# A change to a kernel

A Trainium2 kernel in raw Bass. Each change is traced through the code before it is run; then its result is given, and at the end why.

## The inputs

From the reference program:

~~~python
kernel_name = 'mk_flamingo_gated_d1_seqx_r2_c4f081'
~~~

The reference program's inputs, by name, type and shape:

~~~text
x: float32 [8, 100, 1024]
ctx_512: float32 [8, 722, 256]
g_xattn: float32 [1]
g_ffn: float32 [1]
L0_xattn_Wq: float32 [1024, 1024]
L0_xattn_Wkv_expand: float32 [2048, 256]
L0_xattn_Wout: float32 [1024, 1024]
L0_ffn_w1: float32 [4096, 1024]
L0_ffn_w2: float32 [1024, 4096]
~~~

## The kernel

This version passes the check below. Parts that the changes do not touch are left out, as marked.

~~~python
from contextlib import ExitStack
import concourse.bass as bass
from concourse import mybir
F32 = mybir.dt.float32
BF16 = mybir.dt.bfloat16
F8 = mybir.dt.float8e4
F16 = mybir.dt.float16
I16 = mybir.dt.int16
I32 = mybir.dt.int32
ALU = mybir.AluOpType
ACT = mybir.ActivationFunctionType
AX = mybir.AxisListType
P = 128
B, S, H = 8, 100, 1024
L = 256
HD = 64
F = 4096
N = B * S
HALF = N // 2
HB = B // 2
KC = H // P
LC = L // P
FC = F // P
LN_EPS = 1e-5
Q_EPS = 1e-5
Q_MAX = 127.0
BIG = 3.0e38
TINY = 1e-30
EXPONENT = 0x7F800000
TOP = 2.0 ** 14
XN_SCALE = 2.0 ** 10
NSTAGE = 4
NTILE = FC
NWI = 5
NJOB = 2 * KC
NGROUP = 4 * KC
TT = -(-N // P)
REST = N - (TT - 1) * P
NG = P // REST
NPAIR = 4
HW = FC * P // NPAIR
LAST_PAIR = NPAIR * (TT - 1)
WORK = 4 * H
CUT = 3 * P
SIDE = [slice(0, CUT), slice(CUT, N)]
WIDE = N - CUT
def flamingo_layer(nc, x_tok, x_t, ctx_t, wq, wkv, wv, wout, w1, w2, g_attn, g_ffn, out_t):
    with ExitStack() as ctx:
        def sb(name, shape, dt):
            return ctx.enter_context(nc.sbuf_tensor(name, shape, dt))
        def sem(name):
            return ctx.enter_context(nc.semaphore(name))
        def sems(names):
            return [sem(name) for name in names.split()]
        region_x = sb("region_x", [P, KC * N], F32)
# ... lines 56 to 66 left out
        region_w2 = sb("region_w2", [P, B * H], F32)
# ... lines 68 to 82 left out
        NSM = 4
# ... lines 84 to 87 left out
        NY = 4
# ... lines 89 to 92 left out
        stage = sb("stage", [P, NSTAGE, H], F32)
        region_i = sb("region_i", [P, NWI * H], I16)
        wint = region_i[:].rearrange("p (r m) -> p r m", r=NWI)
        hint = wint[:, 2:4]
        region_d = sb("region_d", [P, 2 * P + H // 2], F32)
        diag = region_d[:, 0:2 * P].rearrange("p (r m) -> p r m", r=2)
        hb = [region_c[:, c * H // 2:(c + 1) * H // 2].bitcast(BF16) for c in range(3)]\
            + [region_d[:, 2 * P:].bitcast(BF16)]
        peaks = region_d[:, 0:2 * P].rearrange("p (r m) -> p r m", r=2)
        peaks_b = region_d[:, 0:P // 2].bitcast(BF16)
        ones_b = region_d[:, 2 * P:2 * P + P // 2].bitcast(BF16)
        ident = sb("ident", [P, P], F32)
        ident_b = sb("ident_b", [P, P], BF16)
        ones = sb("ones", [P, P], F32)
        region_m = sb("region_m", [P, HB * S // 2], F32)
        mask = region_m[0:S, :].bitcast(BF16).rearrange("p (b k) -> p b k", b=HB)
        bn2 = sb("bn2", [P, B, 2, 6], F32)
        mv2 = sb("mv2", [P, B, 2], F32)
        bn, mv = bn2[0:S], mv2[0:S]
# ... lines 112 to 128 left out
        wg = sb("wg", [P, NJOB + 2], F32)
        ws = sb("ws", [P, NJOB + 1], F32)
        wi = sb("wi", [P, NJOB + 1], F32)
        pair = [ctx.enter_context(nc.psum_tensor(f"pair{i}", [P, 1024], F32)) for i in range(2)]
        bank = [p[:, i * 512:(i + 1) * 512] for p in pair for i in range(2)]
        bank += [ctx.enter_context(nc.psum_tensor(f"bank{i}", [P, 512], F32))[:, 0:512] for i in range(4, 8)]
# ... lines 135 to 138 left out
        y_out = [sem(f"y_out{r}") for r in range(NY)]
        wq_in = [sem(f"wq_in{r}") for r in range(2)]
        wkv_in = [sem(f"wkv_in{r}") for r in range(2)]
        wout_in = [sem(f"wout_in{r}") for r in range(3)]
        stage_in = [sem(f"stage_in{r}") for r in range(NSTAGE)]
        consts_made, dve_own, pool_own, act_own, gate_done = sems("consts_made dve_own pool_own act_own gate_done")
        ln1_act, ln1_var, ln1_sd, ln1_ready, x_normed = sems("ln1_act ln1_var ln1_sd ln1_ready x_normed")
        x_normed_pool, tr1_done, xn_hi, xn_lo = sems("x_normed_pool tr1_done xn_hi xn_lo")
        wv_in, v_ws, peaks_made, peak_found, ws_done = sems("wv_in v_ws peaks_made peak_found ws_done")
        w_hi, w_lo = sems("w_hi w_lo")
        proj_done, qk_out, v_out, scores_done, min_done = sems("proj_done qk_out v_out scores_done min_done")
        exp_done, rcp_done, normed, p_turned, pT_out, pv_done = sems("exp_done rcp_done normed p_turned pT_out pv_done")
        attn_out, attn_lo = sems("attn_out attn_lo")
        abs_done, mag_done, sums_done, tot_done, scale_done, w_int = sems("abs_done mag_done sums_done tot_done scale_done w_int")
        w_quant, w_sign = sems("w_quant w_sign")
        o_done, x2_out, x2_turned, mean_done, xc_done = sems("o_done x2_out x2_turned mean_done xc_done")
        ln2_var, ln2_root, k_done, xi_done, xb_done = sems("ln2_var ln2_root k_done xi_done xb_done")
        turned, turn_out, d_done, d6_in, same_made = sems("turned turn_out d_done d6_in same_made")
        hq_in = [sem(f"hq_in{c}") for c in range(NPAIR)]
        f1_done, h_done, parts_made, parts_in, s_done = sems("f1_done h_done parts_made parts_in s_done")
        h_int, hb_dve, hb_act, e_diag, e_done, e_out = sems("h_int hb_dve hb_act e_diag e_done e_out")
        f2_done, y_scaled, y_added = sems("f2_done y_scaled y_added")
        MEAN_SLOT = 14
        SUM_W1 = (0, "S", 0)
        MAX_V = (NJOB, "M", 0)
        job_slot = {4 * (c - 2): c for c in range(2, KC)} | {9 + 2 * o: KC + o for o in range(KC)}
        slot_units = {-2: [(0, "K", 0), (0, "K", 1), (0, "V", 0), (0, "V", 1), (1, "K", 0), (1, "K", 1),
                           (1, "V", 0), (1, "V", 1), (0, "M", 0)],
                      -1: [(0, "Q", 0), (1, "M", 0), (0, "Q", 1)]}
        for c in range(1, KC):
            s = 4 * (c - 1)
            slot_units[s] = [(c, "K", 0), (c, "K", 1)] if c > 1 else []
            slot_units[s + 1] = [(c, "Q", 0)]
            slot_units[s + 2] = [(c, "Q", 1)]
            slot_units[s + 3] = [(c, "V", 0), (c, "V", 1)] if c > 1 else []
        slot_units[MEAN_SLOT].append(SUM_W1)
        slot_units[4 * (KC - 1)] = slot_units.pop(4 * (KC - 1) - 2)
        slot_units[4 * (KC - 1) - 2] = slot_units.pop(4 * (KC - 1) - 3)
        slot_units[3] = [MAX_V] + slot_units[3]
        for s, job in job_slot.items():
            units = slot_units.get(s + 1, [])
            lead = [u for u in units[:1] if u[1] == "K"]
            slot_units[s + 1] = lead + [(job, "M", 0)] + units[len(lead):]
        part_of_q = {}
        for c in range(1, KC):
            s = 4 * (c - 1)
            part_of_q[s, (c, "Q", 0)] = range(2)
            if c < KC - 1:
                part_of_q[s + 1, (c, "Q", 0)] = range(2, KC)
                part_of_q[s + 1, (c, "Q", 1)] = range(1)
                part_of_q[s + 2, (c, "Q", 1)] = range(1, KC)
            else:
                part_of_q[s + 1, (c, "Q", 0)] = range(2, 5)
                part_of_q[s + 2, (c, "Q", 0)] = range(5, KC)
        unit_order = [u for s in sorted(slot_units) for u in slot_units[s]]
        NUMBER = {u: n for n, u in enumerate(unit_order)}
        begun = []
        for s in sorted(slot_units):
            begun += [u for u in slot_units[s] if u not in begun]
            begun += [u for (at, u), ks in part_of_q.items() if at == s and u not in begun]
        BANK = {u: n % 3 for n, u in enumerate(begun)}
        LAST_IN = dict(zip(begun[3:], begun))
        reader = {"K": qk_out, "Q": qk_out, "V": v_out, "S": scale_done, "M": peak_found}
        COPIED = {u: sum(reader[v[1]] is reader[u[1]] for v in unit_order[:n + 1]) for n, u in enumerate(unit_order)}
        HEAD_START = {29: (0, KC - 2), 30: (1, KC - 1), 31: (2, KC - 1)}
        def unit_copied(e, unit):
            e.wait_ge(reader[unit[1]], COPIED[unit])
        def projected(e, unit):
            e.wait_ge(proj_done, NUMBER[unit] + 1)
        ORDER = [0, 1] + [job_slot[t] for t in sorted(job_slot)]
        AT = {job: n for n, job in enumerate(ORDER)}
        EVEN = S // 16 * 16
        SUMMED = [0, 2, 4]
        OWN = [slice(1, HB, 2), slice(HB + 1, B)]
        NSUMMED = [2, 3]
        def x_loaded(e, b):
            e.wait_ge(x_in[b], 16)
            e.wait_ge(x_rest_in[b // HB], 16)
        def job_data(job):
            if job < KC:
                return wq_raw[:, job % 2], wq_p[:, job % 2], wq_in[job % 2], 16 * (job // 2 + 1)
            o = job - KC
            return wout_raw[:, o % 3], wout_p[:, :, o], wout_in[o % 3], 16 * (o // 3 + 1)
        NT = 4 * NTILE
        FIRST_ROUND = MEAN_SLOT + 1
        FFN_SLOT = 47
        def slot_of(n):
            p, k = divmod(n, NTILE)
            if p == 2:
                return 28 + k // 2 if k < 4 else 26 + k if k < 8 else 34 + (k - 8) * 10 // 24
            if p == 3:
                return FFN_SLOT - 2 + k // 2 if k < NSTAGE else FFN_SLOT + (k - NSTAGE) * 24 // 28
            return (2 * k // 5, FIRST_ROUND + 2 * k // 5)[p]
        LOADS = (0, NTILE, 2 * NTILE - NSTAGE, 3 * NTILE - NSTAGE)
        def load_of(n):
            p, k = divmod(n, NTILE)
            return LOADS[p] + k - (NSTAGE if p % 2 else 0)
        def tile_of(k):
            return (k - NSTAGE) % NTILE
# ... lines 238 to 240 left out
        LAST_SLOT = slot_of(NT - 1)
        def tiles_rounded(s):
            return [n // (2 * NTILE) * NTILE + n % NTILE for n in tiles_of.get(s, []) if n // NTILE % 2]
        def stage_tile(n):
            return stage[:, load_of(n) % NSTAGE, :]
        def stage_wait(e, n):
            e.wait_ge(stage_in[load_of(n) % NSTAGE], 16 * (load_of(n) // NSTAGE + 1))
        def abs_by_dve(t):
            return t % 2 == 1 and slot_of(t // NTILE * NTILE + t) < NGROUP
        def measured(e, t):
            e.wait_ge(mag_done if abs_by_dve(t) else abs_done, sum(abs_by_dve(v) == abs_by_dve(t) for v in range(t + 1)))
        def stage_free(e, n):
            load = load_of(n) - NSTAGE
            if load < 0:
                return
            w, i = divmod(load, 2 * NTILE - NSTAGE)
            if i < NTILE - NSTAGE:
                measured(e, w * NTILE + i)
            else:
                e.wait_ge(w_int, w * NTILE + i - (NTILE - NSTAGE) + 1)
        def by_dve(t):
            return t % 2 == 0
        def quantised(e, t):
            e.wait_ge(w_quant if by_dve(t) else w_sign, sum(by_dve(v) == by_dve(t) for v in range(t + 1)))
        def quantised_to(e, last):
            quantised(e, last)
            quantised(e, max(t for t in range(last) if by_dve(t) != by_dve(last)))
        def all_quantised(e, w):
            quantised_to(e, NTILE * (w + 1) - 1)
        def int_slot(t):
            return t % 4 if t < NTILE else (0, 1, 4)[t % 3]
        def quantised_tile(t):
            w, k = divmod(t, NTILE)
            i = tile_of(k)
            return w1_q[:, i] if w == 0 else w2_q[:, i // 4, i % 4 * KC:(i % 4 + 1) * KC]
        AT_OUTPUT_PE = {8: [("x2", 0)], 9: [("x2", 1)], 10: [("x2", 2)], 12: [("xq", 0)], 13: [("xq", 1)],
                        14: [("xq", 2)]}
        AT_OUTPUT_DVE = {8: [("stats", 0)], 9: [("stats", 1), ("absmax", 0)],
# ... lines 279 to 281 left out
        AT_OUTPUT_ACT = {38: [("centre", 0)], 39: [("centre", 1)], 40: [("round", 0), ("centre", 2)],
                         41: [("round", 1)], 42: [("round", 2), ("xq", 0)], 43: [("xq", 1), ("xq", 2)]}
        TURN_X2 = {4 * n - 11: n for n in range(3, TT)}
        TURN_XQ = {4 * n - 6: n for n in range(3, TT)}
        SPREAD_E = {0: (0, 1), 1: (2,), 2: (3,), 3: (4,), 4: (5,), 5: (6,)}
        USE = {("xq", n): n for n in range(TT)}
        TURN_H = {FFN_SLOT + 4 * t + 8: t for t in range(TT)}
        def hq_parts(t):
            if t == TT - 1:
                return [(slice(g * REST, (g + 1) * REST), g, slice(WIDE - REST, WIDE)) for g in range(NG)]
            a = t * P - SIDE[t // 3].start
            return [(slice(0, P), 0, slice(a, a + P))]
        def h_moved(e, t, c):
            e.wait_ge(hq_in[c], 16 * sum(len(hq_parts(v)) for v in range(t + 1) if c < chunks(v)))
        def turn_bank(*use):
            return bank[6 + USE[use] % 2].bitcast(BF16)
        def turn_read(e, *use):
            e.wait_ge(turn_out, USE[use] + 1)
        def was_turned(e, *use):
            e.wait_ge(turned, USE[use] + 1)
        def tokens(n):
            return min(P, N - n * P)
        def ln2_rows(n):
            a = 0 if n < 3 else 1
            return xc_rows[a][:, n % 2], xi_rows[a][:, n % 2], xb_rows[a][:, n % 2]
        def turned_to_sign(i):
            return tiles_rounded(FFN_SLOT + i - 3) if i else []
        LATE = [t for s in range(FFN_SLOT + LAST_PAIR - 2, LAST_SLOT + 1) for t in tiles_rounded(s)]
        def out_bank(u):
            return bank[u % 4]
        def chunks(t):
            return NPAIR if t < TT - 1 else 1
        def by_act(c):
            return c % 2 == 1
        def hb_made(e, t, c):
            e.wait_ge(hb_act if by_act(c) else hb_dve, 2 * t + c // 2 + 1)
        block = ctx.enter_context(nc.Block())
        @block.sync
        def _(sp):
            def load_wq(c):
                if c >= 2:
                    sp.wait_ge(w_lo, AT[c - 2] + 1)
                sp.dma_start(wq_raw[:, c % 2], wq[c]).then_inc(wq_in[c % 2], 16)
            def load_wkv(c):
                if c >= 2:
                    projected(sp, (c - 2, "V", 1))
                sp.dma_start(wkv_sb[:, c % 2], wkv[c]).then_inc(wkv_in[c % 2], 16)
            def load_wout(o):
                if o >= 3:
                    sp.wait_ge(w_lo, AT[KC + o - 3] + 1)
                sp.dma_start(wout_raw[:, o % 3], wout[o]).then_inc(wout_in[o % 3], 16)
            def load_x(half):
                bs = slice(half * HB, (half + 1) * HB)
                sp.dma_start(x_rows[EVEN:S, bs, :], x_tok[bs, EVEN:S, :].rearrange("b t f -> t b f"))\
                    .then_inc(x_rest_in[half], 16)
                for b in range(half * HB, (half + 1) * HB):
                    sp.dma_start(x_rows[0:EVEN, b, :], x_tok[b, 0:EVEN, :]).then_inc(x_in[b], 16)
            def load_tile(n):
                p, k = divmod(n, NTILE)
                if p % 2 and k < NSTAGE:
                    return
                stage_free(sp, n)
                sp.dma_start(stage_tile(n), (w1, w2)[p // 2][tile_of(k) if p % 2 else k])\
                    .then_inc(stage_in[load_of(n) % NSTAGE], 16)
            def turn_h(t):
                was_turned(sp, "xq", 2 if t < 3 else TT - 1)
                for c in range(chunks(t)):
                    hb_made(sp, t, c)
                    for rows, g, where in hq_parts(t):
                        blocks = slice((c + g) * KC, (c + g + 1) * KC)
                        sp.dma_start_transpose(hq[t > 2][:, blocks, where], hb[c][rows, :]).then_inc(hq_in[c], 16)
# ... lines 353 to 400 left out
        def _(pool):
            pool.memset(ident[:], 0.0).then_inc(pool_own, 1)
            pool.memset(ident_b[:], 0.0).then_inc(pool_own, 1)
            pool.memset(mask, 0.0).then_inc(pool_own, 1)
            pool.memset(minus_half[:], -0.5).then_inc(pool_own, 1)
            pool.memset(ones_b, 1.0).then_inc(pool_own, 1)
            pool.memset(ones[:], 1.0).then_inc(consts_made, 1)
            pool.wait_ge(pool_own, 5)
# ... lines 409 to 427 left out
            def inverse_root(n):
                pool.wait_ge(ln2_var, n + 1)
                w = tokens(n)
                nc.gpsimd.tensor_tensor(row[0:w, 2, n:n + 1], row[0:w, 0, n:n + 1], minus_half[0:w, 0:1], ALU.pow)\
                    .then_inc(ln2_root, 1)
            def round_h(t):
                pool.wait_ge(s_done, t + 1)
                for c in range(chunks(t)):
                    if t == 0 and c == 0:
                        all_quantised(pool, 0)
                    if c % 2 == 0 and 2 * t + c // 2:
                        pool.wait_ge(hb_dve, 2 * t + c // 2)
                    if c % 2 == 1 and 2 * t + c // 2:
                        pool.wait_ge(hb_act, 2 * t + c // 2)
                    nc.gpsimd.tensor_scalar(hint[:, c % 2], h_rows[:, t % 2, c, :], row[:, 8, t:t + 1], 0.0,
                                            ALU.mult, ALU.add).then_inc(h_int, 1)
            def ln1_norm(half):
                pool.wait_ge(ln1_ready, half + 1)
                for b in range(half * HB + 1, (half + 1) * HB, 2):
                    nc.gpsimd.tensor_scalar(x_rows[:, b, :], x_rows[:, b, :], tiny[:, 2, b:b + 1], tiny[:, 6, b:b + 1],
                                            ALU.mult, ALU.add).then_inc(x_normed_pool, 1)
# ... lines 449 to 469 left out
        def _(act):
            def root(dst, src):
                return nc.scalar.activation(dst, src, ACT.Sqrt)
# ... lines 473 to 484 left out
            def ln1_root(half):
                act.wait_ge(ln1_var, half + 1)
                root(tiny[:, 1, half * HB:(half + 1) * HB], tiny[:, 0, half * HB:(half + 1) * HB]).then_inc(ln1_sd, 1)
            def copy_xn(m):
                half, c = divmod(m, KC)
                act.wait_ge(tr1_done, m + 1)
                nc.scalar.copy(xn_T[:, 0, c, half * HALF:(half + 1) * HALF], bank[3 + m % 5][:, 0:HALF])\
                    .then_inc(xn_hi, 1)
            def split_hi(job):
                raw, pair, _, _ = job_data(job)
                act.wait_ge(ws_done, AT[job] + 1)
                if 2 <= job < KC:
                    projected(act, (job - 2, "Q", 1))
                nc.scalar.activation(pair[:, 0], raw, ACT.Copy, scale=ws[:, job:job + 1]).then_inc(w_hi, 1)
            def copy_unit(c, kind, half):
                projected(act, (c, kind, half))
                if c >= 2:
                    act.wait_ge(scores_done, 4 * (c - 1))
                src = bank[BANK[c, kind, half]][:, 0:HALF]
                t = slice(half * HALF, (half + 1) * HALF)
                if kind == "K":
                    nc.scalar.copy(k_T[:, c % 2, t], src).then_inc(qk_out, 1)
                else:
                    nc.scalar.activation(q_T[:, c % 2, t], src, ACT.Copy, scale=wi[:, c:c + 1]).then_inc(qk_out, 1)
            def copy_v(c, half):
                projected(act, (c, "V", half))
                nc.scalar.copy(v_rows[:, c % 2, half * HB:(half + 1) * HB, :],
                               bank[BANK[c, "V", half]][0:S, :].rearrange("p (b f) -> p b f", b=HB))\
                    .then_inc(v_out, 1)
            def sign_tile(t):
                act.wait_ge(w_int, t + 1)
                nc.scalar.activation(quantised_tile(t), wint[:, int_slot(t), :].rearrange("p (k m) -> p k m", k=KC),
                                     ACT.Sign, saturate=False).then_inc(w_sign, 1)
            def abs_tile(n):
                p, i = divmod(n, NTILE)
                stage_wait(act, n)
                if n == 2 * NTILE:
                    all_quantised(act, 0)
                t = p // 2 * NTILE + i
                before = [v for v in range(t) if not abs_by_dve(v)]
                if before:
                    measured(act, before[-1])
                nc.scalar.activation(wint[:, 0, :].bitcast(BF16), stage_tile(n), ACT.Abs, accum_out=wsum[:, p // 2, i:i + 1]).then_inc(abs_done, 1)
# ... lines 528 to 552 left out
            for s in range(NGROUP + 3):
# ... lines 554 to 570 left out
                if 2 <= s < NGROUP + 2:
# ... lines 572 to 574 left out
                        act.wait_ge(pv_done, g - 1)
                    nc.scalar.copy(pT[:, g % 2, :], bank[5 + g % 2][0:S, 0:HALF]).then_inc(pT_out, 1)
                if 4 <= s < NGROUP + 3 and s % 2 == 0:
                    q = (s - 4) // 2
                    act.wait_ge(pv_done, 2 * q + 2)
                    if q == 0:
                        act.wait_ge(v_ws, 1)
                    nc.scalar.activation(attn_T[:, 0, q // 2, (q % 2) * HALF:(q % 2 + 1) * HALF], bank[7][:, 0:HALF],
                                         ACT.Copy, scale=ws[:, NJOB:NJOB + 1]).then_inc(attn_out, 1)
                if s - 2 in job_slot:
                    split_hi(job_slot[s - 2])
                for n in tiles_of.get(s, []):
                    if n // NTILE % 2 == 0 and not abs_by_dve(n // (2 * NTILE) * NTILE + n % NTILE):
                        abs_tile(n)
            def centre(n):
                act.wait_ge(mean_done, n + 1)
                if n == 0:
                    act.wait_ge(pv_done, NGROUP)
                if n == 3:
                    act.wait_ge(o_done, 2 * KC)
# ... lines 595 to 602 left out
            def round_x(n):
                act.wait_ge(k_done, n + 1)
                if n >= 2:
                    act.wait_ge(xb_done, n - 1)
                w = tokens(n)
                xc, xi, _ = ln2_rows(n)
                nc.scalar.activation(xi[0:w], xc[0:w], ACT.Copy, scale=row[0:w, 5, n:n + 1]).then_inc(xi_done, 1)
            def copy_xq(n):
                was_turned(act, "xq", n)
                w = tokens(n)
                src = turn_bank("xq", n).rearrange("p (c t) -> p c t", c=KC)[:, :, 0:w]
                nc.scalar.copy(xq_T[:, :, n * P:n * P + w], src).then_inc(turn_out, 1)
# ... lines 615 to 626 left out
            def cast_h(t, c):
                act.wait_ge(h_int, NPAIR * t + c + 1)
                if t:
                    h_moved(act, t - 1, c)
                nc.scalar.copy(hb[c], hint[:, c % 2]).then_inc(hb_act, 1)
            def copy_e(r):
                act.wait_ge(e_done, (3, TT)[r])
                if r == 0:
                    act.wait_ge(f1_done, LAST_PAIR + 1)
                    nc.scalar.copy(e_bc[:, 0:CUT], bank[4][:, 0:CUT]).then_inc(e_out, 1)
                else:
                    nc.scalar.copy(e_bc[:, CUT:N], bank[5][:, 0:WIDE]).then_inc(e_out, 1)
# ... lines 639 to 665 left out
        def _(dve):
            count = [0]
            def link(ins):
                count[0] += 1
                ins.then_inc(dve_own, 1)
                dve.wait_ge(dve_own, count[0])
            def inv_root(hs):
                ve, r, t = (tiny[:, i, hs] for i in (0, 2, 3))
                link(nc.vector.tensor_tensor(t, r, r, ALU.mult))
                link(nc.vector.tensor_tensor(t, t, ve, ALU.mult))
                link(nc.vector.tensor_scalar(t, t, -0.5, 1.5, ALU.mult, ALU.add))
                link(nc.vector.tensor_tensor(r, r, t, ALU.mult))
            def power_below(v):
                link(nc.vector.tensor_scalar(v, v, TINY, None, ALU.max))
                link(nc.vector.tensor_scalar(v.bitcast(I32), v.bitcast(I32), EXPONENT, None, ALU.bitwise_and))
            def largest(job):
                raw, _, arrived, value = job_data(job)
                dve.wait_ge(arrived, value)
                v = wm[:, job:job + 1]
                link(nc.vector.tensor_reduce(v, raw, AX.X, ALU.max, apply_absolute_value=True))
                power_below(v)
                nc.vector.tensor_scalar(peaks_b, ident_b[:], v, 1.0 / TOP, ALU.mult, ALU.mult).then_inc(peaks_made, 1)
            def find_peak(unit, first, count):
                projected(dve, unit)
                src = bank[BANK[unit]][:, 0:count * P].rearrange("p (r m) -> p r m", r=count)
                nc.vector.tensor_reduce(wg[:, first:first + count], src, AX.X, ALU.max).then_inc(peak_found, 1)
                unit_copied(dve, unit)
            def scale(job):
                find_peak((job, "M", 0), job, 1)
                g = wg[:, job:job + 1]
                back = wi[:, NJOB:NJOB + 1]
                if job == KC:
                    dve.wait_ge(gate_done, 1)
                    link(nc.vector.tensor_scalar(back, back, gt[:, 0:1], None, ALU.mult))
                nc.vector.tensor_scalar(wi[:, job:job + 1], g, -HD ** -0.5 / XN_SCALE if job < KC else back, None,
                                        ALU.mult)
                nc.vector.reciprocal(ws[:, job:job + 1], g).then_inc(ws_done, 1)
            def split_lo(job):
                raw, pair, _, _ = job_data(job)
                dve.wait_ge(w_hi, AT[job] + 1)
                nc.vector.scalar_tensor_tensor(pair[:, 1], raw, ws[:, job:job + 1], pair[:, 0],
                                               ALU.mult, ALU.subtract).then_inc(w_lo, 1)
            def ctx_magnitude():
                dve.wait_ge(ctx_in, 16)
                link(nc.vector.tensor_reduce(wm[:, NJOB:NJOB + 1], region_c[:], AX.X, ALU.max,
                                             apply_absolute_value=True))
            def v_magnitudes():
                dve.wait_ge(wv_in, 16)
                link(nc.vector.tensor_reduce(wm[:, NJOB + 1:NJOB + 2], wv_all, AX.X, ALU.max,
                                             apply_absolute_value=True))
                for r in range(2):
                    last = nc.vector.tensor_scalar(peaks[:, r, :], ident[:], wm[:, NJOB + r:NJOB + r + 1], None,
                                                   ALU.mult)
                last.then_inc(peaks_made, 1)
            def attn_scale():
                find_peak(MAX_V, NJOB, 2)
                g = wg[:, NJOB:NJOB + 1]
                link(nc.vector.scalar_tensor_tensor(g, g, float(L), wg[:, NJOB + 1:NJOB + 2], ALU.mult, ALU.mult))
                power_below(g)
                link(nc.vector.reciprocal(ws[:, NJOB:NJOB + 1], g))
                nc.vector.tensor_scalar(wi[:, NJOB:NJOB + 1], g, 1.0 / TOP, None, ALU.mult)
                nc.vector.tensor_scalar(ws[:, NJOB:NJOB + 1], ws[:, NJOB:NJOB + 1], TOP, None, ALU.mult)\
                    .then_inc(v_ws, 1)
            def ln1_stats(b):
                x_loaded(dve, b)
                for t in range(2):
                    last = nc.vector.bn_stats(bn[:, b, t, :], x_rows[:, b, t * 512:(t + 1) * 512])
                link(last)
                link(nc.vector.bn_aggr(mv[:, b, :], bn[:, b, :, :]))
# ... lines 735 to 751 left out
            def xn_low(m):
                half, c = divmod(m, KC)
                t = slice(half * HALF, (half + 1) * HALF)
                dve.wait_ge(xn_hi, m + 1)
                nc.vector.tensor_tensor(xn_T[:, 1, c, t], bank[3 + m % 5][:, 0:HALF], xn_T[:, 0, c, t], ALU.subtract)\
                    .then_inc(xn_lo, 1)
            def copy_v(c, half):
                projected(dve, (c, "V", half))
                if c >= 2:
                    dve.wait_ge(pv_done, 4 * (c - 1))
                nc.vector.tensor_copy(v_rows[:, c % 2, half * HB:(half + 1) * HB, :],
                                      bank[BANK[c, "V", half]][0:S, :].rearrange("p (b f) -> p b f", b=HB))\
                    .then_inc(v_out, 1)
            def clip_tile(t):
                dve.wait_ge(w_int, t + 1)
                nc.vector.tensor_scalar(quantised_tile(t), wint[:, int_slot(t), :].rearrange("p (k m) -> p k m", k=KC),
                                        1.0, -1.0, ALU.min, ALU.max, saturate=False).then_inc(w_quant, 1)
            def sum_tile(n):
                p, i = divmod(n, NTILE)
                stage_wait(dve, n)
                nc.vector.tensor_reduce(wsum[:, p // 2, i:i + 1], stage_tile(n), AX.X, ALU.add,
                                        apply_absolute_value=True).then_inc(mag_done, 1)
            def sum_columns(w):
                tiles = range(NTILE * w, NTILE * (w + 1))
                measured(dve, max(t for t in tiles if abs_by_dve(t)))
                measured(dve, max(t for t in tiles if not abs_by_dve(t)))
                nc.vector.tensor_reduce(wtot[:, w, 0:1], wsum[:, w, :], AX.X, ALU.add).then_inc(sums_done, 1)
            def finish_scale(w):
                if w == 0:
                    projected(dve, SUM_W1)
                else:
                    dve.wait_ge(tot_done, 1)
                src = bank[BANK[SUM_W1] if w == 0 else 5]
                link(nc.vector.tensor_scalar(wtot[:, w, 1:2], src[:, 0:1], 1.0 / (F * H), Q_EPS,
                                             ALU.mult, ALU.max))
                link(nc.vector.reciprocal(wtot[:, w, 2:3], wtot[:, w, 1:2]))
                nc.vector.tensor_scalar(wtot[:, w, 3:4], wtot[:, w, 1:2], 1.0 / Q_MAX, None, ALU.mult)\
                    .then_inc(scale_done, 1)
# ... lines 790 to 808 left out
            def attn_low(q):
                dve.wait_ge(attn_out, q + 1)
                c, t = q // 2, slice(q % 2 * HALF, (q % 2 + 1) * HALF)
                nc.vector.scalar_tensor_tensor(attn_T[:, 1, c, t], bank[7][:, 0:HALF], ws[:, NJOB:NJOB + 1],
                                               attn_T[:, 0, c, t], ALU.mult, ALU.subtract).then_inc(attn_lo, 1)
            def invert_sums(g):
                dve.wait_ge(exp_done, g + 1)
                if g >= 2:
                    dve.wait_ge(normed, g - 1)
                nc.vector.reciprocal(srcp[:, g % 2, :], ssum[:, g % 2, :]).then_inc(rcp_done, 1)
            for s in range(NGROUP):
                if s:
                    invert_sums(s - 1)
                for g in (s, s + 1) if s % 2 == 0 else ():
                    dve.wait_ge(scores_done, g + 1)
                    nc.vector.tensor_reduce(least[:, g % 2, :],
                                            bank[3 + g % 2][0:S, 0:HALF].rearrange("p (b k) -> p b k", b=HB),
                                            AX.X, ALU.min).then_inc(min_done, 1)
                for t in tiles_rounded(s - 1):
                    if by_dve(t):
                        clip_tile(t)
                if s >= 5 and s % 2 == 1:
                    attn_low((s - 5) // 2)
                if s == MEAN_SLOT + 1:
                    finish_scale(0)
                for c, kind, half in slot_units.get(s, []):
                    if kind == "V":
                        copy_v(c, half)
                if s == 3:
                    attn_scale()
                if s - 1 in job_slot:
                    scale(job_slot[s - 1])
                if s in job_slot:
                    largest(job_slot[s])
                if s == 2:
                    v_magnitudes()
                if s - 3 in job_slot:
                    split_lo(job_slot[s - 3])
                for n in tiles_of.get(s, []):
                    if n // NTILE % 2 == 0 and abs_by_dve(n // (2 * NTILE) * NTILE + n % NTILE):
                        sum_tile(n)
                if s == MEAN_SLOT - 1:
                    sum_columns(0)
            invert_sums(NGROUP - 1)
            def gated_add(u):
                half, o = divmod(u, KC)
                dve.wait_ge(o_done, u + 1)
                if u < KC and u % 2 == 0:
                    dve.wait_ge(xT_in[u // 2], 16)
                x2 = x2_T[:, o, half * HALF:(half + 1) * HALF]
                nc.vector.scalar_tensor_tensor(x2, out_bank(u)[:, 0:HALF], wi[:, KC + o:KC + o + 1], x2,
                                               ALU.mult, ALU.add)\
                    .then_inc(x2_out, 1)
            def ln2_stats(n):
                dve.wait_ge(x2_turned, n + 1)
                w = tokens(n)
                for i in range(2):
                    last = nc.vector.bn_stats(bn2[0:w, n % 2, i, :], bank[4 + i][0:w, :])
                link(last)
                link(nc.vector.bn_aggr(mv2[0:w, n, :], bn2[0:w, n % 2, :, :]))
                nc.vector.tensor_scalar(row[0:w, 7, n:n + 1], mv2[0:w, n, 0:1], -1.0, None, ALU.mult)\
                    .then_inc(mean_done, 1)
                nc.vector.tensor_scalar(row[0:w, 0, n:n + 1], mv2[0:w, n, 1:2], LN_EPS, None, ALU.add)\
                    .then_inc(ln2_var, 1)
            def ln2_absmax(n):
                dve.wait_ge(xc_done, n + 1)
                w = tokens(n)
                link(nc.vector.tensor_reduce(row[0:w, 4, n:n + 1], ln2_rows(n)[0][0:w], AX.X, ALU.max,
                                             apply_absolute_value=True))
            def ln2_scales(n):
                dve.wait_ge(ln2_root, n + 1)
                w = tokens(n)
                ve, r, t, am, kk, d = (row[0:w, i, n:n + 1] for i in (0, 2, 3, 4, 5, 6))
                link(nc.vector.tensor_scalar(t, r, r, ve, ALU.mult, ALU.mult))
                link(nc.vector.tensor_scalar(t, t, -0.5, 1.5, ALU.mult, ALU.add))
                link(nc.vector.tensor_scalar(r, r, t, None, ALU.mult))
                link(nc.vector.tensor_scalar(am, am, r, Q_EPS, ALU.mult, ALU.max))
                link(nc.vector.reciprocal(t, am))
                nc.vector.tensor_scalar(kk, t, Q_MAX, r, ALU.mult, ALU.mult).then_inc(k_done, 1)
                nc.vector.tensor_scalar(d, am, wtot[0:w, 0, 3:4], None, ALU.mult).then_inc(d_done, 1)
            def cast_x(n):
                dve.wait_ge(xi_done, n + 1)
                if n >= 2:
                    was_turned(dve, "xq", n - 2)
                w = tokens(n)
                _, xi, xb = ln2_rows(n)
                nc.vector.tensor_copy(xb[0:w], xi[0:w]).then_inc(xb_done, 1)
# ... lines 896 to 906 left out
            def largest_h(i):
                t, c = divmod(i, NPAIR)
                dve.wait_ge(h_done, i + 1)
                last = nc.vector.tensor_reduce(h_part[:, t % 2, c:c + 1], h_rows[:, t % 2, c, :], AX.X, ALU.max,
                                               apply_absolute_value=True)
                link(last)
            def h_scales(t, am):
                link(nc.vector.tensor_scalar(am, am, Q_EPS, None, ALU.max))
                s, e = (row[:, i, t:t + 1] for i in (8, 9))
                link(nc.vector.reciprocal(s, am))
                nc.vector.tensor_scalar(s, s, Q_MAX, None, ALU.mult).then_inc(s_done, 1)
                link(nc.vector.tensor_scalar(e, am, wtot[:, 1, 3:4], gt[:, 1:2], ALU.mult, ALU.mult))
            def tile_scales(t):
                am = row[:, 4, t:t + 1]
                link(nc.vector.tensor_reduce(am, h_part[:, t % 2, :], AX.X, ALU.max))
                h_scales(t, am)
            def spread_parts():
                t = TT - 1
                nc.vector.tensor_scalar(in_group[:], groups[:], h_part[:, t % 2, 0:1], None, ALU.mult)\
                    .then_inc(parts_made, 1)
            def rest_scales():
                t = TT - 1
                dve.wait_ge(parts_in, 1)
                am = row[:, 4, t:t + 1]
                link(nc.vector.tensor_reduce(am, bank[1][:, 0:NG], AX.X, ALU.max))
                h_scales(t, am)
            def cast_h(t, c):
                dve.wait_ge(h_int, NPAIR * t + c + 1)
                if t:
                    h_moved(dve, t - 1, c)
                nc.vector.tensor_copy(hb[c], hint[:, c % 2]).then_inc(hb_dve, 1)
            def diag_e(t):
                if t >= 2:
                    dve.wait_ge(e_done, t - 1)
                w = tokens(t)
                nc.vector.tensor_scalar(diag[0:w, t % 2, 0:w], ident[0:w, 0:w], row[0:w, 9, t:t + 1], None, ALU.mult)\
                    .then_inc(e_diag, 1)
# ... lines 944 to 994 left out
        def _(pe):
            def turn_x(m):
# ... lines 997 to 1006 left out
                last.then_inc(tr1_done, 1)
            def split_product(out, w, x, ks, first, final):
                for k in ks:
                    wk = [w[:, p, k * P:(k + 1) * P] for p in range(2)]
                    xk = [x[:, p, k] for p in range(2)]
                    for n, (a, b) in enumerate(((0, 0), (0, 1), (1, 0))):
                        last = nc.tensor.matmul(out, wk[a], xk[b], start=(k == first and n == 0),
                                                stop=(k == final and n == 2))
                return last
            def project(c, kind, half, ks=range(KC)):
                out = bank[BANK[c, kind, half]]
                if (c, kind, half) in LAST_IN and 0 in ks:
                    unit_copied(pe, LAST_IN[c, kind, half])
                w = wkv_sb[:, c % 2]
                t = slice(half * HALF, (half + 1) * HALF)
                if kind in "KV":
                    pe.wait_ge(wkv_in[c % 2], 16 * (c // 2 + 1))
                    if c == 0:
                        pe.wait_ge(ctx_in, 16)
                if kind == "S":
                    last = total(0)
                elif kind == "M":
                    pe.wait_ge(peaks_made, COPIED[c, kind, half])
                    if c == NJOB:
                        last = nc.tensor.matmul(out[:, 0:2 * P], ones[:], region_d[:, 0:2 * P],
                                                start=True, stop=True)
                    else:
                        last = nc.tensor.matmul(out[:, 0:P], ones_b, peaks_b, start=True, stop=True)
                elif kind == "K":
                    for k in range(LC):
                        last = nc.tensor.matmul(out[:, 0:HALF], w[:, k, :], ctx_sb[:, k, t],
                                                start=(k == 0), stop=(k == LC - 1))
                elif kind == "V":
                    for b in range(HB):
                        n = half * HB + b
                        for k in range(LC):
                            last = nc.tensor.matmul(out[0:S, b * P:(b + 1) * P],
                                                    ctx_sb[:, k, n * S:(n + 1) * S], w[:, LC + k, :],
                                                    start=(k == 0), stop=(k == LC - 1))
                else:
                    pe.wait_ge(w_lo, AT[c] + 1)
                    if c == 0:
                        pe.wait_ge(xn_lo, KC * (half + 1))
                    last = split_product(out[:, 0:HALF], wq_p[:, c % 2], xn_T[:, :, :, t], ks, 0, KC - 1)
                if KC - 1 in ks:
                    last.then_inc(proj_done, 1)
            def scores(q):
                c, half = divmod(q, 2)
                unit_copied(pe, (c, "Q", half))
                unit_copied(pe, (c, "K", half))
                if q == 0:
                    pe.wait_ge(xn_lo, 2 * KC)
                else:
                    pe.wait_ge(exp_done, 2 * q)
                for h in range(2):
                    nc.tensor.matmul(bank[3 + h][0:S, 0:HALF], ident_b[0:S, 0:S],
                                     mask.rearrange("p b k -> p (b k)"), start=True, stop=False)
                for b in range(HB):
                    t = slice((half * HB + b) * S, (half * HB + b + 1) * S)
                    for h in range(2):
                        rows = slice(HD * h, HD * (h + 1))
                        last = nc.tensor.matmul(bank[3 + h][0:S, b * S:(b + 1) * S], q_T[rows, c % 2, t],
                                                k_T[rows, c % 2, t], start=False, stop=(b == HB - 1))
                        if b == HB - 1:
                            last.then_inc(scores_done, 1)
            def turn_p(g):
                pe.wait_ge(normed, g + 1)
                if g >= 2:
                    pe.wait_ge(pT_out, g - 1)
                for b in range(HB):
                    last = nc.tensor.transpose(bank[5 + g % 2][0:S, b * S:(b + 1) * S], sm[:, g % NSM, b, :],
                                               ident[0:S, 0:S])
                last.then_inc(p_turned, 1)
# ... lines 1080 to 1091 left out
            def total(w):
                pe.wait_ge(sums_done, w + 1)
                out = bank[BANK[SUM_W1] if w == 0 else 5]
                return nc.tensor.matmul(out[:, 0:1], ones[:], wtot[:, w, 0:1], start=True, stop=True)
            def out_proj(u, ks=range(KC)):
                half, o = divmod(u, KC)
                if 0 in ks:
                    pe.wait_ge(w_lo, NJOB)
                    if u < 3:
                        pe.wait_ge(v_out, 2 * KC)
# ... lines 1102 to 1104 left out
                    else:
                        pe.wait_ge(x2_out, u - 3)
                pe.wait_ge(attn_lo, 2 * ks[-1] + 1 + half)
                last = split_product(out_bank(u)[:, 0:HALF], wout_p[:, :, o],
                                     attn_T[:, :, :, half * HALF:(half + 1) * HALF], ks, 0, KC - 1)
# ... lines 1110 to 1126 left out
            def turn_free(*use):
                n = USE[use]
                if n == 0:
                    pe.wait_ge(pT_out, NGROUP)
                elif n == 1:
                    pe.wait_ge(attn_lo, 2 * KC)
                else:
                    pe.wait_ge(turn_out, n - 1)
            def turn_xq(n):
                pe.wait_ge(xb_done, n + 1)
                turn_free("xq", n)
                w = tokens(n)
                out = turn_bank("xq", n)
                for c in range(KC):
                    last = nc.tensor.transpose(out[:, c * P:c * P + w], ln2_rows(n)[2][0:w, c * P:(c + 1) * P],
                                               ident_b[0:w, 0:w])
                last.then_inc(turned, 1)
# ... lines 1144 to 1164 left out
            def spread_e(t):
                pe.wait_ge(e_diag, t + 1)
                if t == 0:
                    pe.wait_ge(xc_done, TT)
                    pe.wait_ge(mean_done, TT)
                w = tokens(t)
                nc.tensor.matmul(bank[4 + (t > 2)][:, t * P - SIDE[t > 2].start:t * P - SIDE[t > 2].start + w], ones[0:w, :], diag[0:w, t % 2, 0:w],
                                 start=True, stop=True).then_inc(e_done, 1)
            def gather_parts():
                pe.wait_ge(same_made, 1)
                pe.wait_ge(parts_made, 1)
                pe.wait_ge(h_done, LAST_PAIR + 1)
                nc.tensor.matmul(bank[1][:, 0:NG], same.rearrange("p g t -> p (g t)"), in_group[:],
                                 start=True, stop=True).then_inc(parts_in, 1)
            def output(u):
                half, o = divmod(u, KC)
# ... lines 1181 to 1200 left out
            for n in range(4):
                project(0, "Q", 0, range(n, n + 1))
                turn_x(KC + 4 + n)
            project(0, "Q", 0, range(4, KC))
            project(0, "Q", 1, range(4))
            project(1, "M", 0)
            project(0, "Q", 1, range(4, KC))
            for s in range(NGROUP + 3):
                if s < NGROUP and s % 2 == 0:
                    scores(s // 2)
                held = []
                for unit in slot_units.get(s, []):
                    ks = part_of_q.get((s, unit), range(KC))
                    if unit[1] == "M" and unit is not slot_units[s][-1] \
                            and slot_units[s][slot_units[s].index(unit) + 1][1] == "Q":
                        held.append(unit)
                    elif held:
                        project(*unit, ks[:2])
                        project(*held.pop())
                        project(*unit, ks[2:])
                    else:
                        project(*unit, ks)
                for (at, unit), ks in part_of_q.items():
                    if at == s and KC - 1 not in ks:
                        project(*unit, ks)
                if s in HEAD_START:
                    out_proj(HEAD_START[s][0], range(HEAD_START[s][1]))
                if 2 <= s < NGROUP + 2:
                    turn_p(s - 2)
                if s == NGROUP + 2:
                    out_proj(4)
                if s >= 4 and s % 2 == 0:
                    weigh_v(s // 2 - 2)
                if s == NGROUP + 1:
# ... lines 1235 to 1259 left out
def kernel(x, ctx_512, g_xattn, g_ffn, L0_xattn_Wq, L0_xattn_Wkv_expand, L0_xattn_Wout, L0_ffn_w1, L0_ffn_w2):
# ... lines 1261 to 1263 left out
    def a(v):
        return np.asarray(v)
    x, ctxs = a(x), a(ctx_512)
    def tiles(w):
        o, i = w.shape
        return w.reshape(o // P, P, i // P, P).transpose(0, 3, 2, 1)
# ... lines 1270 to 1287 left out
    aps = [nc.dram_tensor(k, v.shape, mybir.dt.from_np(v.dtype), kind="ExternalInput").ap() for k, v in arrays.items()]
    out = nc.dram_tensor("out_t", (KC, P, N), F32, kind="ExternalOutput").ap()
# ... lines 1290 to 1294 left out
~~~

## The check

Each version is built for the chip and then run in the instruction-level simulator with its race detector on. The run must end, and the outputs must be finite and agree with the reference within bounds. A version can fail by a data race, a semaphore race, a deadlock, NaN or inf, wrong values, a read of memory that it has not written, or a refusal by the build. The simulator fills memory that was never written with NaN and refuses most reads of bytes that still belong to an earlier tile.

## Change 1, to the kernel above

~~~diff
--- before.py
+++ after.py
@@ -99,7 +99,7 @@
         hb = [region_c[:, c * H // 2:(c + 1) * H // 2].bitcast(BF16) for c in range(3)]\
             + [region_d[:, 2 * P:].bitcast(BF16)]
         peaks = region_d[:, 0:2 * P].rearrange("p (r m) -> p r m", r=2)
-        peaks_b = region_d[:, 0:P // 2].bitcast(BF16)
+        peaks_b = region_d[:, 0:3 * P // 2].bitcast(BF16).rearrange("p (r m) -> p r m", r=3)
         ones_b = region_d[:, 2 * P:2 * P + P // 2].bitcast(BF16)
         ident = sb("ident", [P, P], F32)
         ident_b = sb("ident_b", [P, P], BF16)
@@ -145,7 +145,7 @@
         ln1_act, ln1_var, ln1_sd, ln1_ready, x_normed = sems("ln1_act ln1_var ln1_sd ln1_ready x_normed")
         x_normed_pool, tr1_done, xn_hi, xn_lo = sems("x_normed_pool tr1_done xn_hi xn_lo")
         wv_in, v_ws, peaks_made, peak_found, ws_done = sems("wv_in v_ws peaks_made peak_found ws_done")
-        w_hi, w_lo = sems("w_hi w_lo")
+        w_hi, w_lo, diag_made = sems("w_hi w_lo diag_made")
         proj_done, qk_out, v_out, scores_done, min_done = sems("proj_done qk_out v_out scores_done min_done")
         exp_done, rcp_done, normed, p_turned, pT_out, pv_done = sems("exp_done rcp_done normed p_turned pT_out pv_done")
         attn_out, attn_lo = sems("attn_out attn_lo")
@@ -175,10 +175,9 @@
         slot_units[4 * (KC - 1)] = slot_units.pop(4 * (KC - 1) - 2)
         slot_units[4 * (KC - 1) - 2] = slot_units.pop(4 * (KC - 1) - 3)
         slot_units[3] = [MAX_V] + slot_units[3]
+        peaks_at = {}
         for s, job in job_slot.items():
-            units = slot_units.get(s + 1, [])
-            lead = [u for u in units[:1] if u[1] == "K"]
-            slot_units[s + 1] = lead + [(job, "M", 0)] + units[len(lead):]
+            peaks_at.setdefault(s + (2 if job < KC else 3), []).append(job)
         part_of_q = {}
         for c in range(1, KC):
             s = 4 * (c - 1)
@@ -205,8 +204,9 @@
             e.wait_ge(reader[unit[1]], COPIED[unit])
         def projected(e, unit):
             e.wait_ge(proj_done, NUMBER[unit] + 1)
-        ORDER = [0, 1] + [job_slot[t] for t in sorted(job_slot)]
+        ORDER = [0, 1] + [job for s in sorted(peaks_at) for job in peaks_at[s]]
         AT = {job: n for n, job in enumerate(ORDER)}
+        DIAG_AT = {job_slot[s]: n + 1 for n, s in enumerate(sorted(job_slot))}
         EVEN = S // 16 * 16
         SUMMED = [0, 2, 4]
         OWN = [slice(1, HB, 2), slice(HB + 1, B)]
@@ -214,6 +214,10 @@
         def x_loaded(e, b):
             e.wait_ge(x_in[b], 16)
             e.wait_ge(x_rest_in[b // HB], 16)
+        def peak_diag(job):
+            return peaks_b[:, 0 if job < KC else 1 + job % 2]
+        def peak_out(job):
+            return bank[3 + job // KC][:, 512 - P // 2:]
         def job_data(job):
             if job < KC:
                 return wq_raw[:, job % 2], wq_p[:, job % 2], wq_in[job % 2], 16 * (job // 2 + 1)
@@ -581,8 +585,8 @@
                         act.wait_ge(v_ws, 1)
                     nc.scalar.activation(attn_T[:, 0, q // 2, (q % 2) * HALF:(q % 2 + 1) * HALF], bank[7][:, 0:HALF],
                                          ACT.Copy, scale=ws[:, NJOB:NJOB + 1]).then_inc(attn_out, 1)
-                if s - 2 in job_slot:
-                    split_hi(job_slot[s - 2])
+                for job in peaks_at.get(s, []):
+                    split_hi(job)
                 for n in tiles_of.get(s, []):
                     if n // NTILE % 2 == 0 and not abs_by_dve(n // (2 * NTILE) * NTILE + n % NTILE):
                         abs_tile(n)
@@ -684,15 +688,22 @@
                 v = wm[:, job:job + 1]
                 link(nc.vector.tensor_reduce(v, raw, AX.X, ALU.max, apply_absolute_value=True))
                 power_below(v)
-                nc.vector.tensor_scalar(peaks_b, ident_b[:], v, 1.0 / TOP, ALU.mult, ALU.mult).then_inc(peaks_made, 1)
+                nc.vector.tensor_scalar(peak_diag(job), ident_b[:], v, 1.0 / TOP, ALU.mult, ALU.mult)\
+                    .then_inc(peaks_made if job < 2 else diag_made, 1)
             def find_peak(unit, first, count):
                 projected(dve, unit)
                 src = bank[BANK[unit]][:, 0:count * P].rearrange("p (r m) -> p r m", r=count)
                 nc.vector.tensor_reduce(wg[:, first:first + count], src, AX.X, ALU.max).then_inc(peak_found, 1)
                 unit_copied(dve, unit)
+            def peak(job, s):
+                dve.wait_ge(scores_done, s + 1 + job // KC)
+                link(nc.vector.tensor_reduce(wg[:, job:job + 1], peak_out(job), AX.X, ALU.max))
             def scale(job):
-                find_peak((job, "M", 0), job, 1)
                 g = wg[:, job:job + 1]
+                if job < 2:
+                    find_peak((job, "M", 0), job, 1)
+                else:
+                    link(nc.vector.tensor_scalar(g.bitcast(I32), g.bitcast(I32), EXPONENT, None, ALU.bitwise_and))
                 back = wi[:, NJOB:NJOB + 1]
                 if job == KC:
                     dve.wait_ge(gate_done, 1)
@@ -819,6 +830,8 @@
             for s in range(NGROUP):
                 if s:
                     invert_sums(s - 1)
+                for job in peaks_at.get(s, []):
+                    peak(job, s)
                 for g in (s, s + 1) if s % 2 == 0 else ():
                     dve.wait_ge(scores_done, g + 1)
                     nc.vector.tensor_reduce(least[:, g % 2, :],
@@ -836,14 +849,14 @@
                         copy_v(c, half)
                 if s == 3:
                     attn_scale()
-                if s - 1 in job_slot:
-                    scale(job_slot[s - 1])
+                for job in peaks_at.get(s, []):
+                    scale(job)
                 if s in job_slot:
                     largest(job_slot[s])
                 if s == 2:
                     v_magnitudes()
-                if s - 3 in job_slot:
-                    split_lo(job_slot[s - 3])
+                for job in peaks_at.get(s - 1, []):
+                    split_lo(job)
                 for n in tiles_of.get(s, []):
                     if n // NTILE % 2 == 0 and abs_by_dve(n // (2 * NTILE) * NTILE + n % NTILE):
                         sum_tile(n)
@@ -1031,7 +1044,7 @@
                         last = nc.tensor.matmul(out[:, 0:2 * P], ones[:], region_d[:, 0:2 * P],
                                                 start=True, stop=True)
                     else:
-                        last = nc.tensor.matmul(out[:, 0:P], ones_b, peaks_b, start=True, stop=True)
+                        last = nc.tensor.matmul(out[:, 0:P], ones_b, peak_diag(c), start=True, stop=True)
                 elif kind == "K":
                     for k in range(LC):
                         last = nc.tensor.matmul(out[:, 0:HALF], w[:, k, :], ctx_sb[:, k, t],
@@ -1058,6 +1071,11 @@
                     pe.wait_ge(xn_lo, 2 * KC)
                 else:
                     pe.wait_ge(exp_done, 2 * q)
+                for job in peaks_at.get(2 * q, []):
+                    pe.wait_ge(diag_made, DIAG_AT[job])
+                    for i in range(2):
+                        nc.tensor.matmul(peak_out(job), ones_b, peak_diag(job)[:, i * P // 2:(i + 1) * P // 2],
+                                         start=(i == 0), stop=(i == 1))
                 for h in range(2):
                     nc.tensor.matmul(bank[3 + h][0:S, 0:HALF], ident_b[0:S, 0:S],
                                      mask.rearrange("p b k -> p (b k)"), start=True, stop=False)
@@ -1208,18 +1226,8 @@
             for s in range(NGROUP + 3):
                 if s < NGROUP and s % 2 == 0:
                     scores(s // 2)
-                held = []
                 for unit in slot_units.get(s, []):
-                    ks = part_of_q.get((s, unit), range(KC))
-                    if unit[1] == "M" and unit is not slot_units[s][-1] \
-                            and slot_units[s][slot_units[s].index(unit) + 1][1] == "Q":
-                        held.append(unit)
-                    elif held:
-                        project(*unit, ks[:2])
-                        project(*held.pop())
-                        project(*unit, ks[2:])
-                    else:
-                        project(*unit, ks)
+                    project(*unit, part_of_q.get((s, unit), range(KC)))
                 for (at, unit), ks in part_of_q.items():
                     if at == s and KC - 1 not in ks:
                         project(*unit, ks)
~~~

### Trace

1. Hunks in order.
   - `peaks_b` grows from [P, 128] bf16 to three slots of 128 bf16, region_d fp32 columns 0:192.
   - New semaphore `diag_made`.
   - The (job,"M",0) units for jobs 2..15 leave `slot_units`; `peaks_at` maps slots to jobs.
   - `ORDER`/`AT` follow `peaks_at`; `DIAG_AT` follows `job_slot`.
   - `peak_diag` picks a slot; `peak_out` is columns 448:512 of bank 3 (wq) or bank 4 (wout).
   - ACT: `split_hi` moves to `peaks_at[s]`.
   - DVE: `largest` writes `peak_diag(job)`; `peak` is new; `scale` masks; `split_lo` runs one slot after.
   - PE: matmuls into `peak_out` inside `scores`; the `held` logic goes.

2. Schedule by hand. KC = 8. `job_slot` is {0:2, 4:3, 8:4, 12:5, 16:6, 20:7} and {9:8, 11:9, 13:10, 15:11, 17:12, 19:13, 21:14, 23:15}. `peaks_at`: 2:[2], 6:[3], 10:[4], 14:[5], 18:[6], 22:[7]; wout at s+3: 12:[8], 14:[9], 16:[10], 18:[11], 20:[12], 22:[13], 24:[14], 26:[15]. Insertion puts wq first, so slot 14 is [5, 9], 18 is [6, 11], 22 is [7, 13]. All slots are even, so each reaches `scores(s // 2)` through `peaks_at.get(2 * q, [])`. No job is lost. NGROUP is 32.

3. Is `DIAG_AT` the count DVE reaches? `largest(job_slot[s])` runs once per slot in sorted slot order, one increment each, and jobs 0 and 1 go to `peaks_made`. Order 2,3,4,8,9,5,... gives DIAG_AT[2]=1, [3]=2, [4]=3, [8]=4, [9]=6 or 5 by slot: slots 0,4,8,9,11,12,13,15,16 give 8→4, 9→5, 5→6, 10→7, 11→8, 6→9. These match DVE's order. `peaks_made` now counts M units only for 0, 1 and MAX_V. COPIED for M counts M units in `unit_order`: (0,M)=1, (1,M)=2, MAX_V in slot 3 =3. DVE: `largest(0)`, `largest(1)`, then `v_magnitudes` at s = 2. The counts agree.

4. Does `v_magnitudes` overwrite a diagonal? `peaks` covers region_d columns 0:256, all three slots and `ones_b`'s neighbours below 256. At s = 2 it runs after job 2's diagonal (largest at s = 0) has to be read by PE in `scores(1)`. On DVE at s = 2, `peak(2, 2)` comes first: `dve.wait_ge(scores_done, 3)`. `scores_done` 3 comes from scores(1)'s h = 0 matmul, after the peak matmuls in PE order, and matmuls complete in program order. The overwrite is therefore ordered. `link` also makes DVE's own order explicit.

5. Next user: `largest(3)` at s = 4 writes slot 0 while MAX_V's matmul reads columns 0:256. `attn_scale` at s = 3 runs `find_peak(MAX_V)`, whose `projected` wait comes first. Closed. The `ident_b` and `wm` operands are unchanged.

6. Slot reuse among wq: slot 0 written at s = 0,4,8,12,16,20, read in `scores` at 2,6,10,14,18,22; DVE passes `peak` at s = 2,6,... before the next write at s+2. Closed. For wout, slot 1 + job % 2: job 8 (slot 1) written at 9, read at 12; job 10 writes slot 1 at 13, after `peak(8, 12)`. Job 9 slot 2 written at 11, read at 14; job 11 writes at 15. Job 13 written at 19, read at 22; job 15 writes at 23. Closed. Slot 2 ends at fp32 column 192, below `ones_b` at 256:320.

7. `ones_b` lives in `region_d[:, 2 * P:]`, which is hb[3], used later in the FFN. The last read is at s = 26, attention time; h casting waits on much later work. `diag` reuse likewise comes with `diag_e`.

8. PSUM columns. bank 3 scores occupy 0:HALF = 0:400; `peak_out` is 448:512. No overlap in bytes, but the bank is shared. PE writes peak with start=True at i = 0, then the mask matmul with start=True in the same bank. The Trainium skill says a `first_mm` clears bits of the bank, not data. Peak's group is closed before the mask starts, so 448:512 keeps its data. Within the group, i = 1 accumulates onto the 64 columns: bits set by i = 0. Each column is a sum of `ones.T @ diag`, giving g[m]+g[m+64] in each output row. For every output row p the sum over k of diag[k, m] is v[m]/TOP.

9. What value does `peak` take? Max over 64 columns of v[m] + v[m+64], each v a power of two. The max is between vmax and 2·vmax. Masking the exponent yields the power of two below: vmax or 2·vmax. For equal pairs it is exactly 2·vmax. Before, g was vmax/TOP. Then ws = TOP/vmax or half, and wi follows g, so scale is consistent. Could a sum reach more than 2·vmax? No. Is the max over pairs always at least the overall max? Yes. Hence |raw·ws| stays below 2·TOP, as before, with no overflow. Sums of two powers of two times 1/TOP are exact in fp32. A bf16 diagonal holds powers of two exactly.

10. PE write against readers of banks 3 and 4. In `scores(q)` PE waits `exp_done, 2 * q` before writing, so ACT's reads of the previous scores in both banks are over. DVE's min reads precede exp through `min_done` (exp's lines are left out). DVE's `peak` read of the last job: it reads columns 448:512 at slot s, after `scores_done`; next scores (s+2) writes the bank. Is that read ordered before? `peak` precedes `least` on DVE, with a `link` wait, so `min_done` for s and s+1 follows it; exp of groups s and s+1 needs the minima, and PE waits for exp_done. For bank 4 job at s: wait `scores_done, s + 2`, both halves. Closed, given exp waits for min.

11. Does DVE's peak read collide with PE or ACT? `scores_done` s + 1 is the h = 0 last matmul on bank 3, by then PE only has bank 4's last matmul left. For bank 3, PE is done. For bank 4 the wait is s + 2. ACT reading bank 3 for exp of group s needs `min_done`, after `peak`. When both jobs run (s = 14), `peak(5)` then `peak(9)` both precede the minima. At q = 0 no job is present, so the LN1 uses of banks 3 to 7 are not touched; q = 1 is first.

12. Deadlock question: PE at slot s waits `diag_made`, which DVE raises in `largest` at s - 2 or s - 3. DVE at slot s - 2 must not need PE's slot s. At s = 0, `largest(2)` needs wq_raw slot 0 loaded: SP `load_wq(2)` waits `w_lo, AT[0] + 1`. DVE in slots s - 2 waits on scores_done s - 1 and s, from scores(s/2 - 1). Also `scores` at even slot needs exp_done 2q, exp from ACT groups up to s - 1, ACT needing minima made in DVE slot s - 2. `least` comes before `largest` there. Closed.

13. ACT `split_hi` at `peaks_at[s]` waits `ws_done, AT[job] + 1` from DVE's slot s `scale`, and `projected (job - 2, "Q", 1)`. Job 2 needs (0,Q,1), in slot -1; job 3 at s = 6 needs (1,Q,1), emitted at slot 2; job 4 at s = 10 needs (2,Q,1), slot 6; job 7 at 22 needs (5,Q,1) at slot 18. Fine. PE needs w_lo AT[c]+1: (2,Q,0) has parts from slot 4: split_lo(2) at DVE s = 3. Job 3: split_lo at 7, Q parts at slot 8. Job 7: split_lo(7) at 23; Q(7,0) parts at slots 24 on. AT counts follow `ORDER` on DVE, where slot 14's `scale` does 5 then 9, and split_lo at 15 does 5 then 9. `w_hi` on ACT uses the same order. Consistent.

14. DVE raw dependences: does `scale` of job 8 read `back` = wi[NJOB]? `attn_scale` at s = 3, job 8 at s = 12. In slots with two jobs, wq comes first. The `job == KC` link updates `back`, then `wi` reads. Fine. `wi[:, job]` is not linked, but copies wait on w_lo through the projection.

15. Weight loads: `load_wq(c)` waits w_lo AT[c-2]+1. Wq job 3 needs raw slot 1 after job 1. Job 4 `largest` at s = 8 needs load after w_lo of job 2 at s = 3. Job 5 at 12 after job 3's split at 7. Wout: `load_wout(3)` (job 11) waits job 8's w_lo, made at 13; `largest(11)` at s = 15. Job 12 at 17 needs job 9, split at 15. Job 13 at 19 needs job 10, split at 17. Job 15 at 23 needs job 12, split at 21. No cycle on DVE. SP's queue order is left out: loads in line with AT[KC + o - 3] waits could stand behind others.

16. That SP order matters: w_lo thresholds now change. AT: 2→2, 3→3, 4→4, 8→5, 5→6, 9→7, 10→8, 6→9, 11→10, 12→11, 7→12, 13→13, 14→14, 15→15. `load_wq(7)` waits AT[5]+1 = 7, reached at s = 15; needed at s = 20. `load_wout(3)` waits 6, at s = 13. In the old order 5 (slot 12) came after 9 (slot 11). SP order is unseen, but its tile loads depend on slots and carry waits of similar age; no cycle shows in the printed lines.

17. `BANK` is n % 3 over `begun`, with fewer units. `finish_scale(0)` uses BANK[SUM_W1]; LAST_IN is recomputed. Is reader completion for the previous unit always before the next on PE? For slot 14 (c = 4: s = 12): units (4,Q,1), then SUM_W1 on PE. SUM_W1's reader is `finish_scale(0)` at DVE slot 15, which waits only `projected`. The third begun unit after it waits `scale_done` 1. `begun` after slot 14's SUM_W1: slot 15 gives (4,V,0), (4,V,1), slot 16 (5,K,0), which reuses SUM_W1's bank. DVE reaches finish_scale at 15 before `copy_v`. No cycle: DVE at 15 first needs exp 14 and normed-type waits, ordinary.

18. `scale_done` is COPIED[SUM_W1]=1; `peak_found` is now 1, 2, 3 for M units. find_peak: 0, 1, then MAX_V, matching. LAST_IN after part-split units: Q(c,0) begun at slot s_c as a partial while (c,K) sits in slot s_c. With fewer M units three banks must hold Q0 from its start through the next slot. For c = 2: slot 4: K0,K1,Q0 begun; slot 5: Q0 finish, Q1 begun; slot 6: Q1; slot 7: V0,V1; slot 8: K0,K1,Q0. Q1 takes K0's bank, whose reader is ACT's copy; `copy_unit` for c >= 2 waits `scores_done, 4 * (c - 1)` = 4, from scores(1) at slot 2. V0 uses K1's bank, V1 uses Q0's. Copies have ample time. Never are more than three open.

19. c = 7: slots 24..28. `slot_units[28]` gets the old 26, `slot_units[26]` the old 25. Slot 24: K0,K1, Q0 begun; 25: Q0 part 2..5; slot 26: Q0 with part (26, Q0) = 5..KC; 27: V0,V1; 28: Q1. `part_of_q` keys (25, Q0) are served by the second loop. V0 takes K0's bank, V1 K1's, Q1 takes Q0's. Copy placement on ACT is partly unseen; `unit_copied` on a Q0 copied after slot 26 suffices.

20. Head start and other bank 3/4 users: `HEAD_START` out_proj at 29..31 uses banks 0..2. `out_proj` waits `w_lo, NJOB` = 16; split_lo(15) runs at s = 27. Fine, below 29. `out_bank(0)` writing bank 0 waits on left-out lines 1102 to 1104.

21. Operand legality: `peak_diag(job)[:, i*64:...]` is bf16 [128, 64], `ones_b` bf16; output fp32 [128, 64]. `bank[3]` is a pair slice [:, 512:1024], and `[:, 448:]` gives 64 columns. `g.bitcast(I32)` with bitwise_and repeats `power_below`'s form. The mask write covers partitions 0:100, which are quadrants 0..3, and the bits it sets are only those of columns 0:400. The i = 0 clear happens before scores start, with the earlier group already consumed.

22. `ones_b` becomes ready before `ones`' `consts_made` on Pool; peak matmuls follow (0,M) on PE, so that wait has passed. Line 1002-type waits are left out.

23. Weighed: no printed line shows a fault. The riskiest new access is the shared bank tail read by DVE, closed by `dve.wait_ge(scores_done, s + 1 + job // KC)` and, for the next write, `pe.wait_ge(exp_done, 2 * q)` behind `min_done`. The folding of two maxima is closed by the EXPONENT mask. Remaining doubt is the unseen SP order. The forecast is a pass.

Verdict before the run: it passes the check (chance of passing: 77 in 100).

### Result

The version passed the check. It also gave the right result on a Trainium2 chip.

## Why change 1 passed

A near version failed with a data race:

~~~text
RaceCondition: Single-core race (core 0)
WRITE(region_w2) without proper synchronization with prior op READ(region_w2) which is DVE instruction #252, but this WRITE is only synchronized with DVE instructions through #251. The current op is SDMA packets on HWDGE queue of SP (qSPDynamicHW) engines 0,1,2,3,4,5,6,7,8,9,10,11,12,13,14,15 (#78 on engine 0).
[cut]
~~~

From that version to this one:

~~~diff
--- before.py
+++ after.py
@@ -205,6 +205,7 @@
         def projected(e, unit):
             e.wait_ge(proj_done, NUMBER[unit] + 1)
-        ORDER = [0, 1] + [job_slot[t] for t in sorted(job_slot)]
+        ORDER = [0, 1] + [job for s in sorted(peaks_at) for job in peaks_at[s]]
         AT = {job: n for n, job in enumerate(ORDER)}
+        DIAG_AT = {job_slot[s]: n + 1 for n, s in enumerate(sorted(job_slot))}
         EVEN = S // 16 * 16
         SUMMED = [0, 2, 4]
@@ -1072,5 +1073,5 @@
                     pe.wait_ge(exp_done, 2 * q)
                 for job in peaks_at.get(2 * q, []):
-                    pe.wait_ge(diag_made, AT[job] - 1)
+                    pe.wait_ge(diag_made, DIAG_AT[job])
                     for i in range(2):
                         nc.tensor.matmul(peak_out(job), ones_b, peak_diag(job)[:, i * P // 2:(i + 1) * P // 2],
~~~

The riskiest point is a counted semaphore whose order changed. `largest` still runs in `job_slot` order, where job 9 (slot 11) precedes job 5 (slot 12). `scale` and `split_lo` now run in `peaks_at` order, and slot 14 holds 5, then 9. `w_lo` therefore counts job 5 seventh and job 9 eighth. `ORDER` built from `peaks_at` gives `AT[9]` = 7, so `load_wout(4)` waits for 8, after `split_lo(9)` has read its raw tile.

The near version kept `job_slot` order: `AT[9]` was 6, and that load waited for 7, which job 5 supplies. The message fits: an SP DMA write of `region_w2` is ordered through DVE #251 but not read #252. Likely these are `split_lo(6)` and `split_lo(11)`, consecutive in `for job in peaks_at.get(s - 1, [])`: `load_wout(6)` was short in the same way (it waited for 10, which job 6 supplies before job 11); the message does not name them, and the line placing `wout_raw` in a region is left out. In the kernel before the change `split_lo` itself followed `job_slot`, so the old `ORDER` matched.

`DIAG_AT` keeps the other count: diagonals are still made in `job_slot` order, 9 fifth and 5 sixth. `AT[job] - 1` under the new `ORDER` would let job 5 wait for 5 (not run). The deciding rule comes from the code: for a wait to cover a job, its threshold must be at least the job's place in the order of that semaphore's increments.

The trace in hindsight. The forecast was right. Steps 13, 15 and 16 decided it: "AT counts follow `ORDER` on DVE", slot 14 does 5 then 9, and "Job 12 at 17 needs job 9, split at 15"; step 3 settled the diagonal count.

Step 9 is false in "Sums of two powers of two times 1/TOP are exact in fp32": powers more than 23 binades apart do not sum exactly; the EXPONENT mask makes that harmless. Step 3's "[9]=6 or 5" is 5, as its own later list says.

Step 23 ranks the bank tail as riskiest, while the near failure lay in the count order. Steps 10 and 11 rest partly on left-out exp lines, and steps 15 and 16 on the unseen SP order; the pass settles that no deadlock or race arose there in the run.

To carry over. When a change reorders some stages of a pipeline, recount each semaphore's thresholds against the order of its own increments. Stages left in the old order need a separate index, as `DIAG_AT` gives here.
